# Cross-attention, then a softmax-routed expert feed-forward using seven-product block matmuls

A Trainium2 kernel in Tile, and a series of changes to it. Each change is traced through the code, then its result is given.

The kernel normalises `x`, attends over `cx` batch by batch, stores the result `x1` into the `accs` tiles, and computes the expert weights `cw`. The expert part runs over `steps`, where even `n` is a gate product and odd `n` the up product of the same columns; each forms its four output blocks from seven products, every operand being held as a high and a low float32r part. An up step multiplies the gate blocks in `sg` by its own, splits them into `hhi` and `hlo` tiles of four slots each, and queues 14 down-projection groups in `downs`, which later `fill` calls issue on PE. Finished banks D0 to D3 are scaled by `cw` and added into `accs` by `gather`, which also issues the output store for the last expert. `tc.manual_schedule` keeps PE, DVE, ACT and Pool in written order, while slots and semaphores come from the tile framework.

## The inputs

The reference program's inputs, by name, type and shape:

~~~text
x: float32 [16, 112, 256]
ctx_1024: float32 [16, 375, 256]
L0_xattn_Wq: float32 [256, 256]
L0_xattn_bq: float32 [256]
L0_xattn_Wk: float32 [256, 256]
L0_xattn_bk: float32 [256]
L0_xattn_Wv: float32 [256, 256]
L0_xattn_bv: float32 [256]
L0_ffn_w_router: float32 [256, 8]
L0_ffn_w_gating: float32 [256, 8]
L0_ffn_w_gate: float32 [8, 256, 1024]
L0_ffn_w_up: float32 [8, 256, 1024]
L0_ffn_w_down: float32 [8, 1024, 256]
~~~

## The kernel

This version passes the check below. Parts that the changes do not touch are left out, as marked.

~~~python
from contextlib import ExitStack
import concourse.bass as bass
import concourse.tile as tile
from concourse import mybir
from concourse.masks import make_identity
from concourse._compat import with_exitstack
F32 = mybir.dt.float32
FR = mybir.dt.float32r
AF = mybir.ActivationFunctionType
ALU = mybir.AluOpType
ET = mybir.EngineType
AX = mybir.AxisListType
PSUM = bass.MemoryType.PSUM
X_A11, X_A12, X_A22, X_S1, X_S2, X_S3, X_S4 = range(7)
W_B11, W_B22, W_B21, W_T1, W_T2, W_T3, W_T4 = range(7)
PROD = {
    1: (X_A11, W_B11),
    2: (X_A12, W_B21),
    3: (X_S4, W_B22),
    4: (X_A22, W_T4),
    5: (X_S1, W_T1),
    6: (X_S2, W_T2),
    7: (X_S3, W_T3),
}
class Line:
    LAG = {"PE": 0.2, "SP": 0.1}
    SECOND = 0.5
    def __init__(self, rings):
        self.ops = []
        self.writers = {}
        self.uses = {}
        self.rings = rings
        self.made = {r: [] for r in rings}
        self.home = {}
    def op(self, eng, cost, pri, emit, reads=(), writes=(), new=(), waits=(), kb=0, port=False):
        n = len(self.ops)
        if not isinstance(eng, tuple):
            eng, cost, go = (eng,), (cost,), emit
            emit = lambda e: go()
# ... lines 40 to 51 left out
    def run(self):
        ops = self.ops
        end, on, free = {}, {}, {}
        left = set(range(len(ops)))
        line = []
        wire = 2.0
        def gone(k):
            u = self.uses[k]
            return max(end[i] for i in u) if all(i in end for i in u) else None
        def room(ring, tag, now):
            r = self.rings[ring]
            made = self.made[ring]
            if isinstance(r, int):
                if len(made) < r:
                    return 0.0, len(made)
                t = gone(made[-r])
                return (None, None) if t is None else (t, len(made))
            best = (None, None)
            for name in r if tag is None else (tag if isinstance(tag, tuple) else (tag,)):
                last = [k for k in made if self.home[k] == name]
                t = gone(last[-1]) if last else 0.0
                if t is not None and (best[0] is None or max(t, now) <= best[0]):
                    best = (max(t, now), name)
            return best
        while left:
            ready = {}
            for n in left:
                engs, costs, pri, emit, deps, new, kb, port = ops[n]
                if any(d not in end for d in deps):
                    continue
                for e, cost in zip(engs, costs):
                    t = max(
                        (end[d] + (0.0 if on[d] == e else self.LAG.get(on[d], 0.1)) for d in deps), default=0.0
                    )
                    homes = {}
                    for ring, key, *tag in new:
                        r, home = room(ring, tag[0] if tag else None, max(t, free.get(e, 0.0)) - 0.1)
                        if r is None:
                            t = None
                            break
                        t = max(t, r + 0.1 if r else r)
                        homes[key] = home
                    if t is not None:
                        if port:
                            t = max(t, free.get("port", 0.0))
                        if e != engs[0]:
                            t += self.SECOND
                        ready.setdefault(e, []).append((t, pri, n, homes, cost))
            best = None
            for e, c in ready.items():
                at = max(free.get(e, 0.0), min(x[0] for x in c))
                x = min((x for x in c if x[0] <= at + 0.02), key=lambda x: (x[1], x[2]))
                if best is None or at < best[0]:
                    best = (at, e, x)
# ... lines 106 to 142 left out
):
    nc = tc.nc
    P = 128
    B, TQ, D = x.shape
    TK = cx.shape[1]
    E, _, FF = w_gate.shape
    KC = D // P
    NJ = FF // (2 * P)
    NT = B * TQ
    KT = 125
    NK = TK // KT
    G = 4
    GT = G * TQ
    NH = 2
    HT = NT // NH
    HB = B // NH
    N = HT // 2
    NTT = HT // P
    SCALE = 1.0 / 16.0
    EPS = 1e-5
    out_f = out.rearrange("b t d -> (b t) d")
    cpool = ctx.enter_context(tc.tile_pool(name="const", bufs=1))
    fpool = ctx.enter_context(tc.tile_pool(name="ffn", bufs=2))
    spool = ctx.enter_context(tc.tile_pool(name="small", bufs=3))
    pspool = ctx.enter_context(tc.tile_pool(name="ps", bufs=1, space=PSUM))
    ctx.enter_context(tc.manual_schedule(engines={ET.PE, ET.DVE, ET.Activation, ET.Pool}))
    V, GP = nc.vector, nc.gpsimd
    PASSES = ((0, 0), (0, 1), (1, 0))
    def f(t):
        return t.bitcast(F32)
    def psum(tag, name):
        return pspool.tile([P, 512], F32, tag=tag, name=name)
    def shaped(t, shape):
        n = 1
        for d in shape[1:]:
            n *= d
        v = t[: shape[0], :n]
        return v.rearrange("p (a b) -> p a b", a=shape[1]) if len(shape) == 3 else v
    BUFS = {"w": 8, "d": 4, "hhi": 4, "hlo": 4, "s": 11, "v1": 2, "raw": 3, "rawd": 2, "tt": 2, "y": 3}
    AHEAD = {"w": 32, "d": 16, "hhi": 48, "hlo": 32}
    def buf(tag, shape, name, dtype=F32):
        if tag in AHEAD:
            fpool.tile([P, AHEAD.pop(tag)], F32, tag=f"ahead_{tag}", name=f"ahead_{tag}", bufs=1)
        return fpool.tile(shape, dtype, tag=tag, name=name, bufs=BUFS[tag])
# ... lines 187 to 189 left out
    ident = cpool.tile([P, P], F32, name="ident")
    make_identity(nc, ident)
    nhalf = cpool.tile([P, G], F32, name="nhalf")
    nc.vector.memset(nhalf, -0.5)
    warm = cpool.tile([P, G], F32, name="warm")
    ones = cpool.tile([1, P], F32, name="ones")
    nc.vector.memset(ones, 1.0)
    xs_hi = [[cpool.tile([P, N], FR, name=f"xs_hi{h}{i}") for i in range(7)] for h in range(NH)]
    xs_lo = [[cpool.tile([P, N], FR, name=f"xs_lo{h}{i}") for i in range(7)] for h in range(NH)]
    pairs = [(h, b, min(2, NTT - 2 * b)) for h in range(NH) for b in range((NTT + 1) // 2)]
    accs = {(h, b): cpool.tile([P, n, D], F32, name=f"acc{h}{b}") for h, b, n in pairs}
    acc = [accs[h, b][:, i, :] for h, b, n in pairs for i in range(n)]
    cw = cpool.tile([P, NT // P, E], F32, name="cw")
    r_sb = cpool.tile([P, KC], F32, name="r_sb")
    bqk_b = cpool.tile([P, 1], F32, name="bqk_b")
    wr = cpool.tile([P, KC, 2 * E], F32, name="wr")
    WF = 2 * 7 * P
# ... lines 207 to 228 left out
    def blocks_of_x(h, c0, c1):
        return [x1T[h][:, k, s * N + c0 : s * N + c1] for s in range(2) for k in range(KC)]
    def sum_x(h, i, c0=0, c1=N):
        a11, a12, a21, a22 = blocks_of_x(h, c0, c1)
        s1, s2, s3, s4 = (sx[:, k, c0:c1] for k in range(4))
        o, u, v, op = {
            X_S1: (s1, a21, a22, ALU.add), X_S2: (s2, s1, a11, ALU.subtract),
            X_S3: (s3, a11, a21, ALU.subtract), X_S4: (s4, a12, s2, ALU.subtract),
        }[i]
        nc.vector.tensor_tensor(o, u, v, op=op)
    def block_x(h, i, c0, c1):
        a11, a12, a21, a22 = blocks_of_x(h, c0, c1)
        blocks = {X_A11: a11, X_A12: a12, X_A22: a22}
        return blocks[i] if i in blocks else sx[:, i - X_S1, c0:c1]
    def split_hi(h, i, c0=0, c1=N):
        nc.scalar.copy(xs_hi[h][i][:, c0:c1], block_x(h, i, c0, c1))
    def split_lo(h, i, c0=0, c1=N):
        nc.gpsimd.tensor_sub(xs_lo[h][i][:, c0:c1], block_x(h, i, c0, c1), f(xs_hi[h][i][:, c0:c1]))
    steps = [(e, h, j, m) for e in range(E) for h in range(NH) for j in range(NJ) for m in range(2)]
    PER = 2 * NJ
    NW = E * PER
# ... lines 250 to 254 left out
    def load_raw(k):
        e, i = divmod(k, PER)
        j, m = divmod(i, 2)
        fs = slice(2 * j * P, (2 * j + 2) * P)
        raw = buf("raw", [P, 4, P], f"raw{k}")
        nc.sync.dma_start(
            raw.rearrange("p (k s) f -> p k (s f)", k=KC),
            (w_gate, w_up)[m][e, :, fs].rearrange("(k p) f -> p k f", p=P),
        )
        raws[k] = raw
    def load_rawd(q):
        e, j = divmod(q, NJ)
        fs = slice(2 * j * P, (2 * j + 2) * P)
        rawds[q] = buf("rawd", [P, 2, D], f"rawd{q}")
        nc.sync.dma_start(rawds[q], w_down[e, fs, :].rearrange("(s p) d -> p s d", p=P))
    def load_t(k):
        b12, b11, b22, b21 = (raws[k][:, i, :] for i in range(4))
        tt = buf("tt", [P, 4, P], f"tt{k}")
        t1, t2, t3, t4 = (tt[:, i, :] for i in range(4))
        nc.gpsimd.tensor_sub(t1, b12, b11)
        nc.gpsimd.tensor_sub(t3, b22, b12)
        nc.gpsimd.tensor_sub(t2, b22, t1)
        nc.gpsimd.tensor_sub(t4, b21, t2)
        tts[k] = tt
    def wparts(k):
        return ((slice(0, 3), raws[k][:, 1:4]), (slice(3, 7), tts[k]))
    def load_hi(k, part):
        if k not in wts:
            t = buf("w", [P, 2, 7, P], f"w{k}", FR)
            wts[k] = (t[:, 0], t[:, 1])
        d, w = wparts(k)[part]
        nc.scalar.copy(wts[k][0][:, d], w)
    def load_lo(k, *parts):
        for part in parts or (0, 1):
            d, w = wparts(k)[part]
            nc.gpsimd.tensor_sub(wts[k][1][:, d], w, f(wts[k][0][:, d]))
    def load_d(q, *parts):
        for part in parts or (0, 1):
            if part == 0:
                t = buf("d", [P, 2, 2, D], f"wd{q}", FR)
                wds[q] = (t[:, 0], t[:, 1])
                nc.scalar.copy(t[:, 0], rawds[q])
            else:
                nc.gpsimd.tensor_sub(wds[q][1], rawds[q], f(wds[q][0]))
    todo = {}
    def plan(n, what, k):
        todo.setdefault((n, what), []).append(k)
    EARLY = 3
    for k in range(NW):
# ... lines 304 to 308 left out
            if i > EARLY:
                plan(n - 2, "raw", k)
        else:
            n = 2 * PER * (e - 1) + PER + (2, 4, 6, 7, 8, 10, 12, 13)[i]
            plan(n - 2, "raw", k)
        if k > EARLY:
            plan(n - 1, "t", k)
        plan(n, "hi", k)
        plan(n + 1, "lo", k)
    for q in range(E * NJ):
        e, j = divmod(q, NJ)
        if q == 0:
            continue
        n = 2 * j + 1 if e == 0 else 2 * PER * (e - 1) + PER + 2 * j + 7
        plan(n - 3, "rawd", q)
        plan(n, "d", q)
    def due(n, what, *more):
        for k in todo.pop((n, what), ()):
            {"raw": load_raw, "rawd": load_rawd, "t": load_t, "lo": load_lo, "d": load_d,
             "hi": load_hi}[what](k, *more)
    downs = []
    banks = {}
    done = {}
    def down_group():
        n, h, q, fi, t, hs, first, last = downs.pop(0)
        e = q // NJ
        if (h, e) not in banks:
            banks[(h, e)] = {}
        bk_ = banks[(h, e)]
        opening = t // 2 not in bk_
        if opening:
            gather(t // 2)
            bk_[t // 2] = psum(f"D{t // 2}", f"pd{h}_{e}_{t // 2}")
        pd = bk_[t // 2][:, (t % 2) * D : (t % 2 + 1) * D]
        for s, (a, w) in enumerate(PASSES):
            nc.tensor.matmul(
                pd, hs[a][:, t * P : (t + 1) * P], wds[q][w][:, fi, :],
                start=(opening and s == 0), stop=(last and s == 2), skip_group_check=True,
            )
        if last:
            done.setdefault(t // 2, []).append((h, e, t, pd))
    def gather(bank):
        if len(done.get(bank, ())) < min(2, NTT - 2 * bank):
            return
        for h, e, t, pd in done.pop(bank):
            tt = h * NTT + t
            nc.vector.scalar_tensor_tensor(
                acc[tt], pd, cw[:, tt, e : e + 1], acc[tt], op0=ALU.mult, op1=ALU.add
            )
        if e == E - 1:
            t0 = (h * NTT + 2 * bank) * P
            a = accs[h, bank]
            nc.sync.dma_start(
                out_f[t0 : t0 + a.shape[1] * P, :].rearrange("(t p) d -> p t d", p=P), a
            )
    def prod(n, ps, i, start, stop):
        e, h, j, m = steps[n]
        w_ = wts[e * PER + 2 * j + m]
        xi, wi = PROD[i]
        for s, (w, a) in enumerate(PASSES):
            nc.tensor.matmul(
                ps, w_[w][:, wi, :], (xs_hi, xs_lo)[a][h][xi],
                start=(start and s == 0), stop=(stop and s == 2), skip_group_check=True,
            )
    KEEP = 7
    def unwritten(d):
        n, _, _, fi, t = d[:5]
        halves = ((0,), (0, 1), (1,))[(t > 2) + (t > 3)]
        return n == newest[0] and any(f"hlo{T}{1 - fi}" in carry for T in halves)
    newest = [None]
    owed = [0]
    def fill(k, old_only=False):
        owed[0] += k
        while owed[0] and len(downs) > KEEP and not unwritten(downs[0]) and not (
            old_only and downs[0][0] == newest[0]
        ):
            down_group()
            owed[0] -= 1
        if len(downs) <= KEEP:
            owed[0] = 0
    sg = {}
    def tmp(tag, n):
        return buf(tag, [P, N], f"{tag}_{n}")
    def silu(n, blk, src, own=True):
        s = src if own else tmp("s", f"{n}s{blk[0]}")
        nc.scalar.activation(s, src, AF.Silu)
        sg[blk] = s
    carry = {}
    def finish(*names):
        for name in names:
            if name in carry:
                carry.pop(name)()
    def parts(hid, blk):
        T, F = blk
        return [t[:, T * N : (T + 1) * N] for t in hid[F]]
    def keep_hidden(hid, blk):
        hi, lo = parts(hid, blk)
        s = sg[blk]
        nc.scalar.copy(hi, s)
        carry["hlo%d%d" % blk] = lambda: nc.vector.tensor_sub(lo, s, f(hi))
    waiting = []
    def offer(n=1):
        while n and waiting:
            try:
                next(waiting[0])
                n -= 1
            except StopIteration:
                waiting.pop(0)
    def begin(n):
        for what in ("lo", "raw", "rawd", "t"):
            due(n, what)
        hi_now = todo.pop((n, "hi"), ())
        def hi(part):
            for k in hi_now:
                load_hi(k, part)
        hid = None
        if n % 2:
            hid = [
                (buf("hhi", [P, HT], f"hhi{n}_{F}", FR), buf("hlo", [P, HT], f"hlo{n}_{F}", FR)) for F in range(2)
            ]
        return hi, hid
    def leave(hid, blk):
        hi, lo = parts(hid, blk)
        s = sg[blk]
        carry["hhi%d%d" % blk] = lambda: nc.scalar.copy(hi, s)
        carry["hlo%d%d" % blk] = lambda: nc.vector.tensor_sub(lo, s, f(hi))
    def hide(blk, src):
        nc.vector.tensor_mul(sg[blk], sg[blk], src)
    def second_step():
        n = 1
        hi, hid = begin(n)
        pb, pc, pe = (psum(t, f"p{t}{n}")[:, :N] for t in "BCE")
        pa = e0["pa1"]
        offer()
        finish("silu01")
        prod(n, pb, 6, True, True)
        w16 = tmp("s", f"{n}w")
        nc.vector.tensor_add(w16, e0["v11"], pb)
        newest[0] = n
        offer()
        hi(0)
        prod(n, pc, 5, True, False)
        prod(n, pa, 2, False, True)
        hi(1)
        due(n, "d")
        prod(n, pe, 7, True, True)
        u3 = tmp("s", f"{n}u")
        nc.vector.tensor_add(u3, w16, pe)
        c22 = tmp("s", f"{n}c22")
        nc.vector.tensor_add(c22, u3, pc)
        prod(n, pb, 4, True, True)
        nc.vector.tensor_add(u3, u3, pb)
        hide((0, 0), pa)
        offer(2)
        keep_hidden(hid, (0, 0))
        prod(n, pc, 3, False, True)
        nc.vector.tensor_add(w16, w16, pc)
        hide((1, 1), c22)
        leave(hid, (1, 1))
        offer(2)
        hide((1, 0), u3)
        leave(hid, (1, 0))
        hide((0, 1), w16)
        leave(hid, (0, 1))
        queue_downs(n, hid)
    def step(n):
        e, h, j, m = steps[n]
        up = m == 1
        hi, hid = begin(n)
        pb, pc, pe = (psum(t, f"p{t}{n}")[:, :N] for t in "BCE")
        pa = psum("A", f"pA{n}")[:, :N]
        if up:
            gather(2)
            gather(3)
        offer()
        prod(n, pa, 1, True, False)
        nc.scalar.copy(pb, pa)
        offer()
        prod(n, pc, 5, True, False)
        p5 = tmp("v1", f"{n}p5")
        nc.scalar.copy(p5, pc)
        if up:
            newest[0] = n
        else:
            if n > 2:
                finish("hhi11", "hlo00", "hlo01")
            gather(0)
        fill(2, not up)
        prod(n, pb, 6, False, True)
        nc.scalar.copy(pe, pb)
        w16 = tmp("v1", f"{n}w")
        nc.vector.tensor_copy(w16, pb)
        if n == 2:
            hi(0)
        finish("hhi01", "hhi11", "hhi10")
        if n > 2:
            hi(0)
        offer()
        prod(n, pa, 2, False, True)
        if up:
            hide((0, 0), pa)
            hi(1)
            due(n, "d")
        else:
            silu(n, (0, 0), pa, False)
            hi(1)
        prod(n, pc, 3, False, True)
        c12 = tmp("s", f"{n}c12")
        nc.vector.tensor_add(c12, w16, pc)
        offer()
        fill(1, not up)
        prod(n, pe, 7, False, False)
        if up:
            keep_hidden(hid, (0, 0))
        else:
            silu(n, (0, 1), c12)
        c22 = tmp("s", f"{n}c22")
        nc.vector.tensor_add(c22, p5, pe)
        offer()
        if up:
            hide((0, 1), c12)
            keep_hidden(hid, (0, 1))
        else:
            finish("hlo00", "hlo01", "hlo11", "hlo10")
        fill(4, not up)
        if not up:
            gather(1)
        prod(n, pe, 4, False, True)
        if up:
            hide((1, 1), c22)
            leave(hid, (1, 1))
            hide((1, 0), pe)
            leave(hid, (1, 0))
            queue_downs(n, hid)
        else:
            silu(n, (1, 1), c22)
            silu(n, (1, 0), pe, False)
        offer()
    def queue_downs(n, hid):
        e, h, j, m = steps[n]
        order = [(0, t) for t in range(3)] + [(1, t) for t in range(NTT)] + [(0, t) for t in range(3, NTT)]
        seen = set()
        for F, t in order:
            last = j == NJ - 1 and t in seen
            seen.add(t)
            downs.append((n, h, e * NJ + j, 1 - F, t, hid[F], j == 0, last))
    BANKS = ("A", "B", "C", "E", "D0", "D1", "D2", "D3")
    line = Line({
        "bank": BANKS, "xg": 3, "ctx": 11, "xnT0": 1, "xnT1": 1, "qk0": 2, "qk1": 2, "ctT": 6, "p": 2,
        "pT": 3, "aT": 2, "x1": 3, "x1n": 2, "tt": 2, "raw": 3,
    })
    op = line.op
    banks_of = {}
    def copy_on(e, out, src):
        if e == "ACT":
            nc.scalar.copy(out, src)
        else:
            nc.vector.tensor_copy(out, src)
    EITHER = ("ACT", "DVE")
    def bank(key, shape):
        if key not in banks_of:
            name = "_".join(str(x) for x in key)
            banks_of[key] = psum(line.home[key], f"ps_{name}")
        return shaped(banks_of[key], shape)
    def own(bufs, key):
        return bufs[line.home[key] % len(bufs)]
    def many(name, *shape):
        return cpool.tile([P, *shape], F32, name=name)
    stx, mvx = many("stx", B, nc.vector.BN_STATS_DIM), many("mvx", B, nc.vector.BN_AGGR_DIM)
    st1, mv1 = many("st1", B, nc.vector.BN_STATS_DIM), many("mv1", B, nc.vector.BN_AGGR_DIM)
    rsx, nmx, rs1, nm1, cs = (many(n, B) for n in ("rsx", "nmx", "rs1", "nm1", "cs"))
    low, total = (many(n, B) for n in ("low", "total"))
    def load(pri, kb, emit, key, new=(), queue="SP"):
        op(queue, 0.45, pri, emit, writes=(key,), new=new, kb=kb)
    def row(queue, t, v):
        queue.dma_start(t[:1], v.rearrange("(o d) -> o d", o=1))
    def weight(queue, t, w):
        queue.dma_start(t, w.rearrange("(c p) d -> p c d", p=P))
    def load_router():
        nc.sync.dma_start(wr[:, :, :E], w_router.rearrange("(c p) e -> p c e", p=P))
        nc.sync.dma_start(wr[:, :, E:], w_gating.rearrange("(c p) e -> p c e", p=P))
    def load_x(g):
        nc.sync.dma_start(own(xg_b, ("xg", g)), x[g * G : (g + 1) * G].rearrange("b t d -> t b d"))
    def load_ctx(b):
        t = own(ctx_b, ("ctx", b))
        src = cx[b].rearrange("(p c) d -> p c d", c=NK)
        nc.sync.dma_start(t[:TQ], src[:TQ])
        nc.sync.dma_start(t[TQ:], src[TQ:])
    def load_x0(i):
        t = own(xg_b, ("xg", 0))
        nc.sync.dma_start(t[:, i : i + 2, :], x[i : i + 2].rearrange("b t d -> t b d"))
    def x_loaded(g):
        if g:
            op("SP", 0.45, 4 * g - 6, lambda: load_x(g), new=(("xg", ("xg", g)),), kb=448)
            return
        op("SP", 0.45, -22, lambda: load_x0(0), writes=("x0",), new=(("xg", ("xg", 0)),), kb=224)
        op("SP", 0.45, -22, lambda: load_x0(2), writes=(("xg", 0),), kb=224)
    def ctx_loaded(b):
        op("SP", 0.85, b - 3.5, lambda: load_ctx(b), new=(("ctx", ("ctx", b)),), kb=375)
    WARM = 7
    def idle():
        t = psum("A", "idle")
        for _ in range(WARM):
            nc.tensor.matmul(t, zero[:, :P], zero, start=True, stop=True)
# ... lines 613 to 628 left out
    def spread(name, t, pri):
        k = ("b", name)
        op("PE", 0.45, pri, lambda: nc.tensor.matmul(bank(k, [P, D]), ones, t[:1], start=True, stop=True),
           reads=(name + "0",), new=(("bank", k),))
        op("ACT", 0.38, pri, lambda: nc.scalar.copy(t, bank(k, [P, D])), reads=(k,), writes=(name,))
# ... lines 634 to 636 left out
    def turn_bias():
        for j in range(KC):
            nc.tensor.transpose(bank(("bkb",), [P, D])[:, j * P : (j + 1) * P], b_b[:, 1, j * P : (j + 1) * P], ident)
# ... lines 640 to 642 left out
    def turned(s, j):
        k = ("w", s, j)
        def turn():
            for i in range(KC):
                nc.tensor.transpose(
                    bank(k, [P, D])[:, i * P : (i + 1) * P], wn[:, s, i, j * P : (j + 1) * P], ident
                )
        op("PE", 0.22, -10, turn, reads=(f"wn{s}",), new=(("bank", k),))
        op("ACT", 0.31, -10, lambda: nc.scalar.copy(wT[:, s, j, :], bank(k, [P, D])),
           reads=(k,), writes=(("wT", s, j),))
    def joined(i):
        k = ("m", i)
        def join():
            for j in range(KC):
                nc.tensor.matmul(
                    bank(k, [P, D]), wT[:, 0, j, i * P : (i + 1) * P], wT[:, 1, j, :],
                    start=(j == 0), stop=(j == KC - 1),
                )
# ... lines 661 to 665 left out
    def dotted(u, v, out, key, *reads):
        def dot():
            nc.vector.tensor_tensor_reduce(
                out=junk, in0=u, in1=v, scale=SCALE, scalar=0.0, op0=ALU.mult, op1=ALU.add,
                accum_out=out,
            )
        op("DVE", 0.52, -4, dot, reads=reads, writes=(key,), port=True)
    def key_bias():
        for j in range(KC):
            nc.tensor.matmul(
                bank(("vb",), [P, D]), bkb[:, j, :], wT[:, 0, j, :],
                start=(j == 0), stop=(j == KC - 1),
            )
# ... lines 679 to 692 left out
    def group(g):
# ... lines 694 to 696 left out
        def stats(i):
            b = g * G + i
            nc.vector.bn_stats(stx[:TQ, b, :], xt()[:, i, :])
            nc.vector.bn_aggr(mvx[:TQ, b, :], stx[:TQ, b, :])
        for part in ((0, 1), (2, 3)) if g == 0 else (range(G),):
# ... lines 702 to 706 left out
            op("DVE", 0.18, pri,
               lambda of=of: nc.vector.tensor_scalar_add(rsx[:TQ, of], mvx[:TQ, of, 1], EPS),
               reads=(("st", *k),), writes=(("va", *k),))
            op("POOL", 0.55 + 0.165 * (len(part) - 1), pri,
               lambda of=of, n=len(part): nc.gpsimd.tensor_tensor(
                   rsx[:TQ, of], rsx[:TQ, of], nhalf[:TQ, :n], op=ALU.pow),
               reads=(("va", *k),), writes=(("rs", *k),))
# ... lines 714 to 717 left out
        def norm(i):
            if i % 2 == 0:
                xn_t[g, i // 2] = buf("tt", [TQ, 2, D], f"xn{g}_{i}")
            b = g * G + i
            if g == 0 and i % 2:
                nc.vector.tensor_scalar(
                    xn_t[g, i // 2][:, i % 2, :], xt()[:, i, :], mvx[:TQ, b, 0:1], rsx[:TQ, b : b + 1],
# ... lines 725 to 731 left out
        for i in range(G):
            key = ("xn", g, i // 2)
            by_dve = g == 0 and i % 2
            reads = [("nm", g, i), "x0" if g == 0 and i < 2 else ("xg", g)]
            if i % 2:
                reads.append(("xno", g, i // 2))
# ... lines 738 to 748 left out
        def turn(k):
            for i in range(G):
                nc.tensor.transpose(
                    bank(("xT", g, k), [P, GT])[:, i * TQ : (i + 1) * TQ],
                    xn_t[g, i // 2][:, i % 2, k * P : (k + 1) * P], ident[:TQ, :TQ],
                )
# ... lines 755 to 759 left out
        def project(m):
            for k in range(KC):
                nc.tensor.matmul(
                    bank(("qk", g, m, 0), [P, GT]), m_sb[:, k, m * P : (m + 1) * P], xnT_b[k],
                    start=(k == 0), stop=(k == KC - 1),
                )
# ... lines 766 to 773 left out
        def bias(i):
            b = g * G + i
            nc.vector.tensor_tensor_reduce(
                out=junk[:TQ], in0=xn_t[g, i // 2][:, i % 2, :], in1=v_b[:TQ], scale=1.0, scalar=0.0,
                op0=ALU.mult, op1=ALU.add, accum_out=cs[:TQ, b : b + 1],
            )
# ... lines 780 to 785 left out
    def batch(b):
        g, i = divmod(b, G)
        some = (BANKS[4:],) if b >= B - 2 else ()
        col = slice(b, b + 1)
        ct = lambda: own(ctx_b, ("ctx", b))
# ... lines 791 to 796 left out
        def turn(k):
            for c in range(NK):
                nc.tensor.transpose(
                    bank(("cT", b, k), [P, TK])[:, c * KT : (c + 1) * KT],
                    ct()[:, c, k * P : (k + 1) * P], ident[:KT, :KT],
                )
# ... lines 803 to 806 left out
        def score():
            for k in range(KC):
                nc.tensor.matmul(
                    bank(("sc", b), [TQ, TK]), own(qk_b[k], ("qk", g, k))[:, i * TQ : (i + 1) * TQ], ctT(k),
                    start=(k == 0), stop=(k == KC - 1),
                )
        op("PE", 1.33, b, score, reads=(("ctT", b, 0), ("ctT", b, 1), ("qk", g, 0), ("qk", g, 1)),
           new=(("bank", ("sc", b), *some),))
        op("DVE", 0.57, b,
           lambda: nc.vector.reduce_max(top(), bank(("sc", b), [TQ, TK]), axis=AX.X, negate=True),
# ... lines 817 to 825 left out
        def turn_p():
            for c in range(NK):
                nc.tensor.transpose(
                    bank(("pp", b), [KT, NK, TQ])[:, c, :], p()[:, c * KT : (c + 1) * KT], ident[:TQ, :TQ]
                )
        op("PE", 0.33, b, turn_p, reads=(("p", b),), new=(("bank", ("pp", b), *some),))
        op(EITHER, (0.45, 0.48), b, lambda e: copy_on(e, pT(), bank(("pp", b), [KT, NK, TQ])),
           reads=(("pp", b),), new=(("pT", ("pT", b)),))
        op("DVE", 0.16, b, lambda: nc.vector.reciprocal(total[:TQ, col], total[:TQ, col]),
           reads=(("p", b),), writes=(("rl", b),))
        def mix_ctx():
            for k in range(KC):
                for c in range(NK):
                    nc.tensor.matmul(
                        bank(("aa", b), [P, KC, TQ])[:, k, :], ct()[:, c, k * P : (k + 1) * P], pT()[:, c, :],
                        start=(c == 0), stop=(c == NK - 1),
                    )
        op("PE", 1.35, b, mix_ctx, reads=(("pT", b), ("ctx", b)), new=(("bank", ("aa", b), *some),))
        op(EITHER, (0.36, 0.4), b, lambda e: copy_on(e, aT()[:, 0], bank(("aa", b), [P, KC, TQ])),
           reads=(("aa", b),), new=(("aT", ("aT", b)),))
# ... lines 846 to 848 left out
        def project():
            for k in range(KC):
                for s, (a, w) in enumerate(PASSES):
                    nc.tensor.matmul(
                        bank(("po", b), [TQ, D]), aT()[:, a, k, :], (wv_hi, wv_lo)[w][:, k, :],
                        start=(k == 0 and s == 0), stop=(k == KC - 1 and s == 2),
                    )
        op("PE", 0.75, b, project, reads=(("aT", b), ("aTl", b), "wvb"), new=(("bank", ("po", b), *some),))
        op("DVE", 0.5, b,
           lambda: nc.vector.scalar_tensor_tensor(
# ... lines 859 to 861 left out
        def keep():
            t0 = b * TQ
            while t0 < (b + 1) * TQ:
                tt, p0 = divmod(t0, P)
                n = min(P - p0, (b + 1) * TQ - t0)
                nc.sync.dma_start(acc[tt][p0 : p0 + n, :], x1()[t0 - b * TQ : t0 - b * TQ + n, :])
                t0 += n
        op("SP", 0.9, b - 10, keep, reads=(("x1", b),), kb=112)
        def stats():
            nc.vector.bn_stats(st1[:TQ, b, :], x1())
            nc.vector.bn_aggr(mv1[:TQ, b, :], st1[:TQ, b, :])
            nc.vector.tensor_scalar_add(rs1[:TQ, col], mv1[:TQ, b, 1:2], EPS)
            nc.vector.tensor_scalar_mul(nm1[:TQ, col], mv1[:TQ, b, 0:1], -1.0)
# ... lines 875 to 879 left out
        def norm():
            t[0] = buf("y", [TQ, D], f"x1n{b}")
            nc.scalar.activation(
                t[0], x1(), AF.Identity, bias=nm1[:TQ, col], scale=rs1[:TQ, col]
            )
# ... lines 885 to 888 left out
        def turn_x1():
            for k in range(KC):
                nc.tensor.transpose(
                    bank(("xx", b), [P, KC, TQ])[:, k, :], t[0][:, k * P : (k + 1) * P], ident[:TQ, :TQ]
                )
        op("PE", 0.21, b, turn_x1, reads=(("x1n", b),), new=(("bank", ("xx", b), *some),))
        h, at = divmod(b, HB)
        op(EITHER, (0.36, 0.4), b,
# ... lines 897 to 903 left out
    lgs = [spool.tile([P, NTT, 2, E], F32, tag=f"lg{h}", name=f"lg{h}", bufs=1) for h in range(NH)]
    lmx = spool.tile([P, NTT, 2], F32, tag="lmx", name="lmx", bufs=1)
    lpr = spool.tile([P, NTT, E], F32, tag="lpr", name="lpr", bufs=1)
    lps = spool.tile([P, NTT], F32, tag="lps", name="lps", bufs=1)
    def route(h):
# ... lines 909 to 911 left out
        def logits(j):
            for k in range(KC):
                nc.tensor.matmul(
                    bank(key, [P, NTT, 2 * E])[:, j, :], x1T[h][:, k, j * P : (j + 1) * P], wr[:, k, :],
                    start=(k == 0), stop=(k == KC - 1),
                )
        for j in range(NTT):
            b0, b1 = j * P // TQ, (j * P + P - 1) // TQ
            op("PE", 0.46, pri, lambda j=j: logits(j),
               reads=["wr"] + [("x1T", h * HB + b) for b in range(b0, b1 + 1)] + ([key] if j else []),
               writes=((key,) if j else ()), new=(() if j else (("bank", key, *((BANKS[4:],) if h else ())),)))
        op("ACT", 0.26, pri,
           lambda: nc.scalar.copy(lg, bank(key, [P, NTT, 2 * E]).rearrange("p j (s e) -> p j s e", s=2)),
           reads=(key,), writes=(("l", h),))
        def shift():
            nc.vector.reduce_max(lmx, lg, axis=AX.X)
            nc.vector.tensor_sub(lg, lg, lmx.unsqueeze(3).to_broadcast([P, NTT, 2, E]))
        op("DVE", 0.9, pri, shift, reads=[("l", h)] + ([("cw", 0)] if h else []), writes=(("ls", h),))
        def exps():
            nc.scalar.activation(lg[:, :, 0, :], lg[:, :, 0, :], AF.Exp)
            nc.scalar.activation(lg[:, :, 1, :], lg[:, :, 1, :], AF.Exp, scale=10.0)
        op("ACT", 0.5, pri, exps, reads=(("ls", h),), writes=(("le", h), "exp"))
        def sums():
            nc.vector.reduce_sum(lmx, lg, axis=AX.X)
            nc.vector.reciprocal(lmx, lmx)
        def shares():
            nc.vector.tensor_mul(lg, lg, lmx.unsqueeze(3).to_broadcast([P, NTT, 2, E]))
            nc.vector.tensor_mul(lpr, lg[:, :, 0, :], lg[:, :, 1, :])
        def rest():
            nc.vector.reduce_sum(lps, lpr, axis=AX.X)
            nc.vector.tensor_scalar_add(lps, lps, 1e-9)
            nc.vector.reciprocal(lps, lps)
        def weights():
            nc.vector.tensor_mul(
                cw[:, h * NTT : (h + 1) * NTT, :], lpr, lps.unsqueeze(2).to_broadcast([P, NTT, E])
            )
        if h:
# ... lines 949 to 954 left out
    def split(h, i, pri, *reads):
        op("ACT", 0.57, pri, lambda: split_hi(h, i), reads=reads, writes=(("xh", h, i),))
        op("POOL", 1.12, pri, lambda: split_lo(h, i), reads=(("xh", h, i),) + reads, writes=(("xs", h, i),))
    early = lambda h: [("x1T", h * HB + b) for b in range(HB // 2)]
    late = lambda h: [("x1T", h * HB + b) for b in range(HB // 2, HB)]
    route(0)
    for h in range(NH):
        for i in (X_A11, X_A12):
            split(h, i, (6.5, 28)[h], *early(h))
    for n, i in enumerate((X_S1, X_S2, X_S3, X_S4)):
        op("DVE", 0.63, 9.5 + 0.1 * n, lambda i=i: sum_x(0, i),
           reads=early(0) + late(0) + [("sx", k) for k in (X_S1, X_S2, X_S3, X_S4)[:n]], writes=(("sx", i),),
           port=True)
    for i in (X_S2, X_S1, X_S3, X_A22, X_S4):
        split(0, i, 10.5, *late(0), *([("sx", i)] if i != X_A22 else []))
    route(1)
    M = N // 2
    there = [("x1T", HB + b) for b in (0, 1, HB // 2, HB // 2 + 1)]
    SUMS = (X_S1, X_S2, X_S3, X_S4)
    for n, i in enumerate(SUMS):
        op("DVE", 0.36, 29 + 0.1 * n, lambda i=i: sum_x(1, i, 0, M),
           reads=there + [("sx1", k) for k in SUMS[:n]] + [("xs", 0, k) for k in SUMS], writes=(("sx1", i),),
           port=True)
    for i in (X_A22, X_S1, X_S2, X_S3, X_S4):
        of = there + ([("sx1", i)] if i != X_A22 else [])
        op("ACT", 0.37, 29, lambda i=i: split_hi(1, i, 0, M), reads=of, writes=(("xh1", i),))
        op("POOL", 0.62, 29, lambda i=i: split_lo(1, i, 0, M), reads=[("xh1", i)] + of, writes=(("xs1", i),))
    PLACES = {
        0: [("xg", 1), ("ctx", 9)], 1: [("xg", 2), ("ctx", 10)], 2: [("x1T", b) for b in range(HB)],
# ... lines 984 to 1002 left out
    def first(tag, i, start, stop):
        if tag not in e0:
            e0[tag] = bank(("first", tag), [P, N])
        prod(0, e0[tag], i, start, stop)
    def P1(tag, i, start, stop, reads=(), fresh=False):
        key = ("first", tag)
        xi = PROD[i][0]
        op("PE", 0.61, 30, lambda: first(tag, i, start, stop),
           reads=(("xs", 0, xi), ("w", 0)) + tuple(reads) + (() if fresh else (key,)),
           writes=(() if fresh else (key,)), new=((("bank", key, tag),) if fresh else ()))
    tail_s = [("ctT", b, k) for b in range(B - 3, B) for k in range(KC)]
    def v1_():
        e0["v1"] = tmp("v1", 0)
        nc.scalar.copy(e0["v1"], e0["A"])
    def add(out, u, v, *reads, waits=()):
        def go():
            if out not in e0:
                e0[out] = tmp("s", f"0{out}")
            nc.vector.tensor_add(e0[out], e0[u], e0[v])
        op("DVE", 0.63, 30, go, reads=reads, writes=((out, len(reads), v),), waits=waits)
        return (out, len(reads), v)
    P1("A", 1, True, False, fresh=True)
    op("ACT", 0.54, 30, v1_, reads=(("first", "A"),), writes=("v1",),
       waits=[("aT", B - 2), ("aTl", B - 2)])
    P1("B", 6, True, True, fresh=True)
    w16 = add("w", "v1", "B", "v1", ("first", "B"), waits=tail_s)
    P1("C", 5, True, False, fresh=True)
    P1("A", 2, False, True, reads=("v1",))
    def silu0():
        silu(0, (0, 0), e0["A"], False)
    op("ACT", 1.9, 30, silu0, reads=(("first", "A"), "exp", w16), writes=("silu0",))
    P1("E", 7, True, True, fresh=True)
    u3 = add("u", "w", "E", w16, ("first", "E"))
    c22 = add("c22", "u", "C", u3, ("first", "C"))
    P1("B", 4, True, True, reads=(w16,))
    c21 = add("c21", "u", "B", u3, ("first", "B"), c22)
    P1("C", 3, False, True, reads=(c22,))
    c12 = add("c12", "w", "C", u3, c21, ("first", "C"), c22)
    op("ACT", 0.58, 30, lambda: silu(0, (1, 1), e0["c22"]), reads=(c22, c21, "silu0"), writes=("silu11",))
    op("ACT", 0.58, 30, lambda: silu(0, (1, 0), e0["c21"]), reads=(c21, "silu11"), writes=("silu10",))
    def second():
        e0["pa1"] = bank(("second",), [P, N])
        prod(1, e0["pa1"], 1, True, False)
    def v1_second():
        e0["v11"] = tmp("v1", 1)
        nc.scalar.copy(e0["v11"], e0["pa1"])
    op("PE", 0.61, 31, second, reads=(("w", 1), ("xs", 0, X_A11)), new=(("bank", ("second",), BANKS[4:]),))
    line.uses["second",].append(None)
    op("ACT", 0.54, 31, v1_second, reads=(("second",), "v1"), writes=("v11",), waits=[("aT", B - 1), ("aTl", B - 1)])
    line.run()
    carry["silu01"] = lambda: silu(0, (0, 1), e0["c12"])
    for what in ("raw", "rawd"):
        due(0, what)
    def later(what, *blocks):
        return lambda: [what(1, i, M, N) for i in blocks]
    REST = {
        3: [later(sum_x, X_S1, X_S2), later(split_hi, X_A22, X_S1), later(split_lo, X_A22), later(sum_x, X_S3),
            later(split_hi, X_S2), later(sum_x, X_S4)],
        4: [later(split_lo, X_S1), later(split_hi, X_S3), later(split_lo, X_S2), later(split_hi, X_S4),
            later(split_lo, X_S3), later(split_lo, X_S4)],
        7: tail[:1], 8: tail[1:2], 9: tail[2:3], 10: tail[3:],
    }
    def parts_of(pieces):
        for piece in pieces:
            piece()
            yield
    for n in range(1, len(steps)):
        if n in REST:
            waiting.append(parts_of(REST[n]))
        step(n) if n > 1 else second_step()
        offer()
        assert not waiting
    KEEP = 0
    finish("hhi11", "hhi10", "hlo00", "hlo01", "hlo11", "hlo10")
    while downs:
        down_group()
        for bank_ in range(4):
            gather(bank_)
    assert not todo, todo
_INS = [
    "x", "ctx_1024", "L0_xattn_Wq", "L0_xattn_bq", "L0_xattn_Wk", "L0_xattn_bk", "L0_xattn_Wv",
    "L0_xattn_bv", "L0_ffn_w_router", "L0_ffn_w_gating", "L0_ffn_w_gate", "L0_ffn_w_up",
    "L0_ffn_w_down",
]
_OUTS = [((16, 112, 256), "float32")]
def kernel(**inputs):
    import numpy as _np
    import concourse.bacc as _bacc
    import concourse.tile as _tile
    from concourse import mybir as _mybir
    from concourse.bass_utils import run_bass_kernel_spmd as _run
    nc = _bacc.Bacc("TRN2", target_bir_lowering=False, num_devices=1)
    arrays, args = {}, []
    for name in _INS:
        a = _np.ascontiguousarray(inputs[name])
        arrays[f"in_{name}_dram"] = a
        args.append(
            nc.dram_tensor(
                f"in_{name}_dram", a.shape, _mybir.dt.from_np(a.dtype), kind="ExternalInput"
            ).ap()
        )
    for i, (shape, dtype) in enumerate(_OUTS):
        dt = _mybir.dt.from_np(_np.dtype(dtype))
        args.append(nc.dram_tensor(f"out_{i}_dram", shape, dt, kind="ExternalOutput").ap())
    with _tile.TileContext(nc) as tc:
        kernel_body(tc, *args)
    r = _run(nc, [arrays], core_ids=[0])
    got = tuple(r.results[0][f"out_{i}_dram"] for i in range(len(_OUTS)))
    return got[0]
~~~

## The check

Each version is built for the chip and then run in the instruction-level simulator with its race detector on. The run must end, and the outputs must be finite and agree with the reference within bounds. A version can fail by a data race (a PSUM bank conflict among them), a semaphore race, a deadlock, NaN or inf, wrong values, a read of memory that it has not written, or a refusal by the build. The simulator fills memory that was never written with NaN and refuses most reads of bytes that still belong to an earlier tile. Tile gives a tile its slot at its first write; tiles of one tag take their slots in the order in which the code first writes them, while other ready work may be reordered; a deadlock over slots is found when the kernel is built.

## Change 1, to the kernel above

~~~diff
--- before.py
+++ after.py
@@ -347,15 +347,18 @@
             )
         if last:
             done.setdefault(t // 2, []).append((h, e, t, pd))
-    def gather(bank):
-        if len(done.get(bank, ())) < min(2, NTT - 2 * bank):
+    added = {}
+    def gather(bank, some=False):
+        size = min(2, NTT - 2 * bank)
+        if len(done.get(bank, ())) < (1 if some else size):
             return
         for h, e, t, pd in done.pop(bank):
             tt = h * NTT + t
             nc.vector.scalar_tensor_tensor(
                 acc[tt], pd, cw[:, tt, e : e + 1], acc[tt], op0=ALU.mult, op1=ALU.add
             )
-        if e == E - 1:
+            added[h, bank, e] = added.get((h, bank, e), 0) + 1
+        if e == E - 1 and added[h, bank, e] == size:
             t0 = (h * NTT + 2 * bank) * P
             a = accs[h, bank]
             nc.sync.dma_start(
@@ -475,8 +478,7 @@
         e, h, j, m = steps[n]
         up = m == 1
         hi, hid = begin(n)
-        pb, pc, pe = (psum(t, f"p{t}{n}")[:, :N] for t in "BCE")
-        pa = psum("A", f"pA{n}")[:, :N]
+        pa, pb, pc = (psum(t, f"p{t}{n}")[:, :N] for t in "ABC")
         if up:
             gather(2)
             gather(3)
@@ -487,14 +489,15 @@
         prod(n, pc, 5, True, False)
         p5 = tmp("v1", f"{n}p5")
         nc.scalar.copy(p5, pc)
+        finish("fourth")
         if up:
             newest[0] = n
         else:
             if n > 2:
                 finish("hhi11", "hlo00", "hlo01")
             gather(0)
-        fill(2, not up)
         prod(n, pb, 6, False, True)
+        pe = psum("E", f"pE{n}")[:, :N]
         nc.scalar.copy(pe, pb)
         w16 = tmp("v1", f"{n}w")
         nc.vector.tensor_copy(w16, pb)
@@ -516,7 +519,6 @@
         c12 = tmp("s", f"{n}c12")
         nc.vector.tensor_add(c12, w16, pc)
         offer()
-        fill(1, not up)
         prod(n, pe, 7, False, False)
         if up:
             keep_hidden(hid, (0, 0))
@@ -528,25 +530,29 @@
         if up:
             hide((0, 1), c12)
             keep_hidden(hid, (0, 1))
+            hide((1, 1), c22)
+            leave(hid, (1, 1))
+            queue_downs(n, hid)
         else:
             finish("hlo00", "hlo01", "hlo11", "hlo10")
-        fill(4, not up)
+            silu(n, (1, 1), c22)
+        fill(7, not up)
         if not up:
             gather(1)
-        prod(n, pe, 4, False, True)
-        if up:
-            hide((1, 1), c22)
-            leave(hid, (1, 1))
-            hide((1, 0), pe)
-            leave(hid, (1, 0))
-            queue_downs(n, hid)
-        else:
-            silu(n, (1, 1), c22)
-            silu(n, (1, 0), pe, False)
         offer()
+        def fourth():
+            prod(n, pe, 4, False, True)
+            if up:
+                hide((1, 0), pe)
+                leave(hid, (1, 0))
+            else:
+                silu(n, (1, 0), pe, False)
+        carry["fourth"] = fourth
     def queue_downs(n, hid):
         e, h, j, m = steps[n]
         order = [(0, t) for t in range(3)] + [(1, t) for t in range(NTT)] + [(0, t) for t in range(3, NTT)]
+        if n == len(steps) - 1:
+            order = [(F, t) for t in range(NTT) for F in range(2)]
         seen = set()
         for F, t in order:
             last = j == NJ - 1 and t in seen
@@ -1073,11 +1079,13 @@
         offer()
         assert not waiting
     KEEP = 0
-    finish("hhi11", "hhi10", "hlo00", "hlo01", "hlo11", "hlo10")
+    for _ in range(3):
+        down_group()
+    finish("fourth", "hhi11", "hhi10", "hlo00", "hlo01", "hlo11", "hlo10")
     while downs:
         down_group()
         for bank_ in range(4):
-            gather(bank_)
+            gather(bank_, True)
     assert not todo, todo
 _INS = [
     "x", "ctx_1024", "L0_xattn_Wq", "L0_xattn_bq", "L0_xattn_Wk", "L0_xattn_bk", "L0_xattn_Wv",
~~~

The change holds each step's last product back as `fourth` for the next step, moves the allocation of `pe` and the call to `queue_downs`, merges the fills, and lets the tail gather partial banks. Two things are to be checked: whether every `down_group` runs after the `hhi` and `hlo` parts it reads are written, and whether `gather` stores each `accs` tile only with all its rows added.

`NTT` is 7, so `queue_downs` appends 14 groups. `second_step` queues step 1's 14. In step 2 the head's `n` equals `newest[0]`, so `fill(7, not up)` runs nothing and `owed[0]` stays 7. In step 3 `queue_downs` precedes the fill: 28 are queued, 14 are owed, and exactly step 1's 14 run. Step 3's own 14 remain and stop the fill of step 4, so the pattern repeats: every up step ends with its own 14 groups queued and nothing older.

After the last step the tail calls `down_group()` three times ahead of `finish`, without asking `unwritten`. The head is that step's group F = 0, t = 0. Its first two passes read `hhi` columns 0 to 127, written by `keep_hidden(hid, (0, 0))`. Its third pass reads those columns of the `hlo` tile of `hid[0]`. Their only writer is still held as `carry["hlo00"]`.

`gather` compares `added` with `size`, 2 or 1 for bank 3, so each store would carry all rows. The matmul reads unwritten `hlo` bytes before any tail store.

Verdict: it reads memory that it has not written, or goes out of bounds.

Result: the version read memory that it had not written, or went out of bounds.

~~~text
RuntimeError: Attempt to read data for sbuf tensor hlo127_0_10953 (id: 1272) accessed memory that's potentially conflicting with
  - hlo123_1_10678 (line 186, id: 1246)
~~~

## Change 2, to the kernel above

~~~diff
--- before.py
+++ after.py
@@ -493,8 +493,8 @@
             if n > 2:
                 finish("hhi11", "hlo00", "hlo01")
             gather(0)
-        fill(2, not up)
         prod(n, pb, 6, False, True)
+        pe = psum("E", f"pE{n}")[:, :N]
         nc.scalar.copy(pe, pb)
         w16 = tmp("v1", f"{n}w")
         nc.vector.tensor_copy(w16, pb)
~~~

The change drops `fill(2, not up)` from `step` and takes a second tile of tag "E" for `pe` after product 6. Two things are to be checked: whether the remaining fills run the queued `down_group` calls before the slots of `hhi`, `hlo` and `d` are needed again, and whether the first "E" tile leaves the slot free for the second.

`queue_downs` appends 14 groups: F = 0 with t 0 to 2, F = 1 with t 0 to 6, then F = 0 with t 3 to 6. The fills now grant 1 + 4 = 5 a step. `old_only` holds step 1's 14 through step 2; step 3 cuts them to 7 and queues 14. Steps 4 and 5 run seven of step 1 and three of step 3. Steps 6 and 7 run ten more, leaving step 3's last group, F = 0, t = 6.

In step 7 `keep_hidden(hid, (0, 1))` first writes that step's second `hhi` tile. The four slots hold step 3's `hid[0]`, both tiles of step 5 and step 7's first, so this ACT copy waits for the leftover group. That group sits in step 8's `fill(1, not up)`, behind product 6 on PE. Product 6 accumulates onto `pb`, which `nc.scalar.copy(pb, pa)` fills, and that copy stands behind the waiting one on ACT. The circle is closed.

The first "E" tile is never written and takes no slot. The second waits only for the previous step's uses, written ahead of it.

Verdict: it deadlocks.

Result: the version deadlocked.

~~~text
DeadlockException: Deadlock detected!
Tile raw11_2325 (needed by I-2326, InstDMACopy from kernel.py::260) is waiting for a slot of tag 'raw' of pool 'ffn' (bufs=3); all of that tag's slots are held by raw10_2251, raw8_1978, raw9_2114.
Tile rawd6_2555 (needed by I-2556, InstDMACopy from kernel.py::269) is waiting for a slot of tag 'rawd' of pool 'ffn' (bufs=2); all of that tag's slots are held by rawd4_2253, rawd5_2396.
Tile hhi7_1_1914 (needed by I-1960, InstTensorCopy from kernel.py::407) is waiting for a slot of tag 'hhi' of pool 'ffn' (bufs=4); all of that tag's slots are held by hhi3_0_1612, hhi5_0_1780, hhi5_1_1782, hhi7_0_1912.
If the tiles on a line above must be live at the same time, raise bufs= for their tag or give some of them another tag.
  line 1107, in kernel: with _tile.TileContext(nc) as tc:
~~~

## Change 3, to the kernel above

~~~diff
--- before.py
+++ after.py
@@ -347,8 +347,10 @@
             )
         if last:
             done.setdefault(t // 2, []).append((h, e, t, pd))
-    def gather(bank):
-        if len(done.get(bank, ())) < min(2, NTT - 2 * bank):
+    added = {}
+    def gather(bank, some=False):
+        size = min(2, NTT - 2 * bank)
+        if len(done.get(bank, ())) < (1 if some else size):
             return
         for h, e, t, pd in done.pop(bank):
             tt = h * NTT + t
@@ -487,14 +489,15 @@
         prod(n, pc, 5, True, False)
         p5 = tmp("v1", f"{n}p5")
         nc.scalar.copy(p5, pc)
+        finish("fourth")
         if up:
             newest[0] = n
         else:
             if n > 2:
                 finish("hhi11", "hlo00", "hlo01")
             gather(0)
-        fill(2, not up)
         prod(n, pb, 6, False, True)
+        pe = psum("E", f"pE{n}")[:, :N]
         nc.scalar.copy(pe, pb)
         w16 = tmp("v1", f"{n}w")
         nc.vector.tensor_copy(w16, pb)
@@ -516,7 +519,6 @@
         c12 = tmp("s", f"{n}c12")
         nc.vector.tensor_add(c12, w16, pc)
         offer()
-        fill(1, not up)
         prod(n, pe, 7, False, False)
         if up:
             keep_hidden(hid, (0, 0))
@@ -528,25 +530,30 @@
         if up:
             hide((0, 1), c12)
             keep_hidden(hid, (0, 1))
+            hide((1, 1), c22)
+            leave(hid, (1, 1))
         else:
             finish("hlo00", "hlo01", "hlo11", "hlo10")
-        fill(4, not up)
-        if not up:
-            gather(1)
-        prod(n, pe, 4, False, True)
+            silu(n, (1, 1), c22)
+        fill(7, not up)
         if up:
-            hide((1, 1), c22)
-            leave(hid, (1, 1))
-            hide((1, 0), pe)
-            leave(hid, (1, 0))
             queue_downs(n, hid)
         else:
-            silu(n, (1, 1), c22)
-            silu(n, (1, 0), pe, False)
+            gather(1)
         offer()
+        def fourth():
+            prod(n, pe, 4, False, True)
+            if up:
+                hide((1, 0), pe)
+                leave(hid, (1, 0))
+            else:
+                silu(n, (1, 0), pe, False)
+        carry["fourth"] = fourth
     def queue_downs(n, hid):
         e, h, j, m = steps[n]
         order = [(0, t) for t in range(3)] + [(1, t) for t in range(NTT)] + [(0, t) for t in range(3, NTT)]
+        if n == len(steps) - 1:
+            order = [(F, t) for t in range(NTT) for F in range(2)]
         seen = set()
         for F, t in order:
             last = j == NJ - 1 and t in seen
@@ -1073,11 +1080,13 @@
         offer()
         assert not waiting
     KEEP = 0
-    finish("hhi11", "hhi10", "hlo00", "hlo01", "hlo11", "hlo10")
+    for _ in range(3):
+        down_group()
+    finish("fourth", "hhi11", "hhi10", "hlo00", "hlo01", "hlo11", "hlo10")
     while downs:
         down_group()
         for bank_ in range(4):
-            gather(bank_)
+            gather(bank_, True)
     assert not todo, todo
 _INS = [
     "x", "ctx_1024", "L0_xattn_Wq", "L0_xattn_bq", "L0_xattn_Wk", "L0_xattn_bk", "L0_xattn_Wv",
~~~

The change defers each step's product 4 into `fourth`, merges the fills into one `fill(7, not up)`, takes `pe` a second time, and lets the tail gather single tiles of a bank. Two things are to be checked: whether the last store to each `out_f` row carries the fully added `accs`, and whether `fourth` runs before anything needs its `sg`, `hhi` or `hlo` block.

In the tail a two-tile bank is gathered in two calls, and `if e == E - 1:` stores the whole `accs` tile after each. The last step's order finishes t = 0 to 6 in turn, so the first store carries an odd tile not yet added. That tile's `scalar_tensor_tensor` writes into the `accs` tile the store reads, so the tracked write-after-read holds it until the DMA completes. The Trainium skill's page "DMA: Bandwidth & Descriptors" states that the full semaphore count means the data has landed. The second store reads the new sum, so complete rows land last. Inside the loop both tiles are added before one store.

`finish("fourth")` runs a step's product 4 in the next step, ahead of the next assignment and of the new `pe`'s first write. A gate's `silu` thus precedes the up step's `hide((1, 0), pe)`. That hide runs in the following gate, where the `hhi` and `hlo` finishes precede `fill(7, not up)`. This fill starts with 21 groups and runs the 7 of an older up step. Seven older groups also cover the tail's three `down_group()` calls.

Verdict: it passes the check.

Result: the version passed the check.

## Change 4, on top of change 3

~~~diff
--- before.py
+++ after.py
@@ -357,7 +357,8 @@
             nc.vector.scalar_tensor_tensor(
                 acc[tt], pd, cw[:, tt, e : e + 1], acc[tt], op0=ALU.mult, op1=ALU.add
             )
-        if e == E - 1:
+            added[h, bank, e] = added.get((h, bank, e), 0) + 1
+        if e == E - 1 and added[h, bank, e] == size:
             t0 = (h * NTT + 2 * bank) * P
             a = accs[h, bank]
             nc.sync.dma_start(
@@ -477,8 +478,7 @@
         e, h, j, m = steps[n]
         up = m == 1
         hi, hid = begin(n)
-        pb, pc, pe = (psum(t, f"p{t}{n}")[:, :N] for t in "BCE")
-        pa = psum("A", f"pA{n}")[:, :N]
+        pa, pb, pc = (psum(t, f"p{t}{n}")[:, :N] for t in "ABC")
         if up:
             gather(2)
             gather(3)
~~~

The change counts the tiles added per bank so that the output store waits for the count, and allocates `pa`, `pb` and `pc` together without the early `pe`. Two things are to be checked: whether `added[h, bank, e]` reaches `size` exactly once for each stored bank, and whether every use of `pe` in `step` follows its one remaining allocation.

In `queue_downs` every t is listed twice, and `last` is true only at its second listing when `j == NJ - 1`. Each (h, e, t) therefore enters `done` once: two entries for banks 0 to 2 and one for bank 3, which is `size`. `downs` is first in, first out, and opening a bank for the next (h, e) calls `gather(t // 2)` first, so entries of two passes never mix. A full gather raises the count from 0 to `size` inside the loop and compares afterwards. The tail's single gathers count 1, then 2. Either way one call meets the equality, and the tail calls `gather(bank_, True)` after every remaining group, so each bank is stored once.

`nc.scalar.copy(pe, pb)`, product 7, the add into `c22` and the closure `fourth` all stand after `pe = psum("E", f"pE{n}")[:, :N]`. The earlier `finish("fourth")` uses the previous call's own `pe`. Tag "E" has one slot; the old tile's last users are product 4 and the `hide` or `silu` in that closure. They are written before the new tile's first write, so the slot frees without a circle.

Verdict: it passes the check.

Result: the version passed the check.

## Change 5, on top of change 4

~~~diff
--- before.py
+++ after.py
@@ -532,6 +532,7 @@
             keep_hidden(hid, (0, 1))
             hide((1, 1), c22)
             leave(hid, (1, 1))
+            queue_downs(n, hid)
         else:
             finish("hlo00", "hlo01", "hlo11", "hlo10")
             silu(n, (1, 1), c22)
~~~

The change adds a call to `queue_downs(n, hid)` in the up branch of `step`, ahead of `fill(7, not up)`. Two things are to be checked: whether each up step enters its groups in `downs` exactly once, and whether no group that `fill` reaches reads an `hhi` or `hlo` block whose write is still held in `carry` or `fourth`.

`step` already calls `queue_downs(n, hid)` after `fill(7, not up)`, so from step 3 on an up step enters its 14 groups twice, 28 in all, while the fills grant 7 a step. Step 2 runs nothing and owes 7. Step 3 runs step 1's 14 and leaves its own 28. `old_only` stops step 4, step 5 runs 14 of them, and steps 6 and 7 run seven each. Steps 8 and 9 run 14 of step 5's 28, so 14 remain.

Step 9's `keep_hidden(hid, (0, 0))` needs an `hhi` slot. All four belong to steps 5 and 7, whose groups are still queued, so this ACT copy waits. Step 5's next groups stand in step 10's fill, behind product 6 on PE. Product 6 accumulates onto `pb`, filled by `nc.scalar.copy(pb, pa)`, which stands behind the waiting copy on ACT. Neither engine can move.

Every group these fills reach belongs to an earlier up step whose `carry` entries are already finished, so no unwritten block is read. Doubled groups would also sum each product twice, but the slot circle stops the build first.

Verdict: it deadlocks.

Result: the version deadlocked.

~~~text
DeadlockException: Deadlock detected!
Tile raw11_2382 (needed by I-2383, InstDMACopy from kernel.py::260) is waiting for a slot of tag 'raw' of pool 'ffn' (bufs=3); all of that tag's slots are held by raw10_2306, raw8_2013, raw9_2159.
Tile rawd6_2627 (needed by I-2628, InstDMACopy from kernel.py::269) is waiting for a slot of tag 'rawd' of pool 'ffn' (bufs=2); all of that tag's slots are held by rawd4_2308, rawd5_2458.
Tile hhi9_0_2089 (needed by I-2132, InstTensorCopy from kernel.py::410) is waiting for a slot of tag 'hhi' of pool 'ffn' (bufs=4); all of that tag's slots are held by hhi5_0_1778, hhi5_1_1780, hhi7_0_1941, hhi7_1_1943.
If the tiles on a line above must be live at the same time, raise bufs= for their tag or give some of them another tag.
  line 1117, in kernel: with _tile.TileContext(nc) as tc:
~~~

## Change 6, on top of change 4

~~~diff
--- before.py
+++ after.py
@@ -357,8 +357,7 @@
             nc.vector.scalar_tensor_tensor(
                 acc[tt], pd, cw[:, tt, e : e + 1], acc[tt], op0=ALU.mult, op1=ALU.add
             )
-            added[h, bank, e] = added.get((h, bank, e), 0) + 1
-        if e == E - 1 and added[h, bank, e] == size:
+        if e == E - 1:
             t0 = (h * NTT + 2 * bank) * P
             a = accs[h, bank]
             nc.sync.dma_start(
@@ -501,10 +500,8 @@
         nc.scalar.copy(pe, pb)
         w16 = tmp("v1", f"{n}w")
         nc.vector.tensor_copy(w16, pb)
-        if n == 2:
-            hi(0)
-        finish("hhi01", "hhi11", "hhi10")
         if n > 2:
+            finish("hhi10")
             hi(0)
         offer()
         prod(n, pa, 2, False, True)
@@ -514,6 +511,9 @@
             due(n, "d")
         else:
             silu(n, (0, 0), pa, False)
+            if n == 2:
+                hi(0)
+                finish("hhi01", "hhi11", "hhi10")
             hi(1)
         prod(n, pc, 3, False, True)
         c12 = tmp("s", f"{n}c12")
@@ -553,7 +553,7 @@
         e, h, j, m = steps[n]
         order = [(0, t) for t in range(3)] + [(1, t) for t in range(NTT)] + [(0, t) for t in range(3, NTT)]
         if n == len(steps) - 1:
-            order = [(F, t) for t in range(NTT) for F in range(2)]
+            order = [(F, t) for t in (0, 2, 4, 1, 3, 5, 6) for F in range(2)]
         seen = set()
         for F, t in order:
             last = j == NJ - 1 and t in seen
@@ -1063,8 +1063,8 @@
     def later(what, *blocks):
         return lambda: [what(1, i, M, N) for i in blocks]
     REST = {
-        3: [later(sum_x, X_S1, X_S2), later(split_hi, X_A22, X_S1), later(split_lo, X_A22), later(sum_x, X_S3),
-            later(split_hi, X_S2), later(sum_x, X_S4)],
+        3: [later(sum_x, X_S1, X_S2), later(split_hi, X_A22), later(split_lo, X_A22), later(sum_x, X_S3),
+            later(split_hi, X_S1, X_S2), later(sum_x, X_S4)],
         4: [later(split_lo, X_S1), later(split_hi, X_S3), later(split_lo, X_S2), later(split_hi, X_S4),
             later(split_lo, X_S3), later(split_lo, X_S4)],
         7: tail[:1], 8: tail[1:2], 9: tail[2:3], 10: tail[3:],
~~~

The change removes the count before the output store, reorders the last step's down groups, and moves some `finish`, `hi(0)` and `split_hi` calls. Two things are to be checked: whether each `out_f` row ends with the fully added `accs` when `gather` takes one tile at a time, and whether every `hhi` block is written before its `hlo` subtraction reads it.

The tail order finishes t = 0, 2, 4, 1, 3, 5, 6, and `gather(bank_, True)` adds one tile and stores the whole `accs` tile each time. The store after t = 0 carries tile 1 without its last expert. Adding t = 1 writes into the `accs` tile that this store reads, so the tracked write-after-read waits for that DMA's full count, at which its data has landed (the Trainium skill, "DMA: Bandwidth & Descriptors"). The next store reads the new sum and lands last. Tiles 2 with 3 and 4 with 5 behave the same way, and bank 3 has one tile. Loop gathers add both tiles before storing.

In step 2 `finish("hhi01", "hhi11", "hhi10")` now follows the `silu`, still ahead of the gate branch's `finish("hlo00", "hlo01", "hlo11", "hlo10")`. For later gates, `keep_hidden` wrote blocks (0, 0) and (0, 1) at once in the up step. `finish("fourth")` has entered `hhi10`, `hhi11` leads its own finish, and `finish("hhi10")` comes before the `hlo` list. In `REST`, each `split_hi` still precedes its `split_lo` and, except for `X_A22`, which has no sum, follows its `sum_x`.

Verdict: it passes the check.

Result: the version passed the check.

## Change 7, on top of change 4

~~~diff
--- before.py
+++ after.py
@@ -489,7 +489,6 @@
         prod(n, pc, 5, True, False)
         p5 = tmp("v1", f"{n}p5")
         nc.scalar.copy(p5, pc)
-        finish("fourth")
         if up:
             newest[0] = n
         else:
~~~

The change removes the call `finish("fourth")` from `step`, leaving the one after the loop. Two things are to be checked: whether each step's `fourth` runs before `carry["fourth"]` is assigned again, and whether block (1, 0) of `sg`, `hhi` and `hlo` is written before the hides and down groups that read it.

Each `step` ends with `carry["fourth"] = fourth`, and no `finish` call inside the loop names "fourth" any more. Every assignment after step 2's discards the closure of the step before; only the last step's is popped, after the loop.

Step 1's four blocks come from `second_step`, so its 14 groups read written data. In step 3 `keep_hidden` writes (0, 0) and (0, 1), and step 4 finishes `hhi11`. The `leave(hid, (1, 0))` of step 3 stands only in the discarded closure, so columns 448 to 895 of `hid[0]`'s `hhi` and `hlo` have no writer. The groups are F = 0 with t 0 to 2, F = 1 with t 0 to 6, then F = 0 with t 3 to 6. Steps 3 and 4 run step 1's, step 5 the first seven of step 3's, step 6 the other seven. The fourth of these, F = 0, t = 3, reads `hhi` columns 384 to 511 in its first pass. Columns 448 to 511 were never written. `unwritten` does not stop it, since its `n` of 3 differs from `newest[0]`, which is 5.

Verdict: it reads memory that it has not written, or goes out of bounds.

Result: the version read memory that it had not written, or went out of bounds.

~~~text
RuntimeError: Attempt to read data for sbuf tensor hhi3_0_1606 (id: 171) accessed memory that's potentially conflicting with
  - ctx2_134 (line 186, id: 61)
~~~

## Change 8, on top of change 4

~~~diff
--- before.py
+++ after.py
@@ -478,7 +478,8 @@
         e, h, j, m = steps[n]
         up = m == 1
         hi, hid = begin(n)
-        pa, pb, pc = (psum(t, f"p{t}{n}")[:, :N] for t in "ABC")
+        pb, pc, pe = (psum(t, f"p{t}{n}")[:, :N] for t in "BCE")
+        pa = psum("A", f"pA{n}")[:, :N]
         if up:
             gather(2)
             gather(3)
@@ -489,7 +490,6 @@
         prod(n, pc, 5, True, False)
         p5 = tmp("v1", f"{n}p5")
         nc.scalar.copy(p5, pc)
-        finish("fourth")
         if up:
             newest[0] = n
         else:
@@ -501,10 +501,8 @@
         nc.scalar.copy(pe, pb)
         w16 = tmp("v1", f"{n}w")
         nc.vector.tensor_copy(w16, pb)
-        if n == 2:
-            hi(0)
-        finish("hhi01", "hhi11", "hhi10")
         if n > 2:
+            finish("hhi10")
             hi(0)
         offer()
         prod(n, pa, 2, False, True)
@@ -514,6 +512,9 @@
             due(n, "d")
         else:
             silu(n, (0, 0), pa, False)
+            if n == 2:
+                hi(0)
+                finish("hhi01", "hhi11", "hhi10")
             hi(1)
         prod(n, pc, 3, False, True)
         c12 = tmp("s", f"{n}c12")
@@ -553,7 +554,7 @@
         e, h, j, m = steps[n]
         order = [(0, t) for t in range(3)] + [(1, t) for t in range(NTT)] + [(0, t) for t in range(3, NTT)]
         if n == len(steps) - 1:
-            order = [(F, t) for t in range(NTT) for F in range(2)]
+            order = [(F, t) for t in (0, 2, 4, 1, 3, 5, 6) for F in range(2)]
         seen = set()
         for F, t in order:
             last = j == NJ - 1 and t in seen
@@ -1063,8 +1064,8 @@
     def later(what, *blocks):
         return lambda: [what(1, i, M, N) for i in blocks]
     REST = {
-        3: [later(sum_x, X_S1, X_S2), later(split_hi, X_A22, X_S1), later(split_lo, X_A22), later(sum_x, X_S3),
-            later(split_hi, X_S2), later(sum_x, X_S4)],
+        3: [later(sum_x, X_S1, X_S2), later(split_hi, X_A22), later(split_lo, X_A22), later(sum_x, X_S3),
+            later(split_hi, X_S1, X_S2), later(sum_x, X_S4)],
         4: [later(split_lo, X_S1), later(split_hi, X_S3), later(split_lo, X_S2), later(split_hi, X_S4),
             later(split_lo, X_S3), later(split_lo, X_S4)],
         7: tail[:1], 8: tail[1:2], 9: tail[2:3], 10: tail[3:],
~~~

The change drops `finish("fourth")` from `step`, restores the early `pe` allocation, reorders the last step's down groups, and moves some `finish`, `hi(0)` and `split_hi` calls. Two things are to be checked: whether every `hhi` block is written before its `hlo` subtraction reads it, and whether each step's `fourth` runs before `carry["fourth"]` is assigned again.

In step 2 `finish("hhi01", "hhi11", "hhi10")` precedes the gate branch's `hlo` list, so step 1's four blocks are subtracted after their high parts exist. In later up steps `keep_hidden` writes (0, 0) and (0, 1) at once, and the next gate finishes `hhi11` before `hlo11`. For block (1, 0), `finish("hhi10")` finds no entry, because in `step` the call `leave(hid, (1, 0))` stands only inside `fourth`. No subtraction reads an unwritten `hhi`, since in the loop that block gets none, and the tail's `finish` runs the last step's `hhi10` before its `hlo10`.

`carry["fourth"] = fourth` ends every call of `step`, and only the line after the loop pops it, so each closure but the last is overwritten. Step 3 therefore never writes columns 448 to 895 of its `hid[0]` tiles. Step 1's 14 groups run in steps 3 and 4, seven each. Step 5 runs seven of step 3's, and step 6 continues with F = 1, t 4 to 6, then F = 0, t = 3. That group's first matmul reads `hhi` columns 384 to 511, of which 448 onward hold nothing this tile wrote. `unwritten` passes it because `newest[0]` is 5. The early "E" tile is never written and plays no part.

Verdict: it reads memory that it has not written, or goes out of bounds.

Result: the version read memory that it had not written, or went out of bounds.

~~~text
RuntimeError: Attempt to read data for sbuf tensor hhi3_0_1607 (id: 171) accessed memory that's potentially conflicting with
  - ctx2_134 (line 186, id: 61)
~~~

## Change 9, on top of change 4

~~~diff
--- before.py
+++ after.py
@@ -1080,13 +1080,11 @@
         offer()
         assert not waiting
     KEEP = 0
-    for _ in range(3):
-        down_group()
-    finish("fourth", "hhi11", "hhi10", "hlo00", "hlo01", "hlo11", "hlo10")
+    finish("hhi11", "hhi10", "hlo00", "hlo01", "hlo11", "hlo10")
     while downs:
         down_group()
         for bank_ in range(4):
-            gather(bank_, True)
+            gather(bank_)
     assert not todo, todo
 _INS = [
     "x", "ctx_1024", "L0_xattn_Wq", "L0_xattn_bq", "L0_xattn_Wk", "L0_xattn_bk", "L0_xattn_Wv",
~~~

The change removes the three `down_group` calls after the loop, takes "fourth" out of the final `finish`, and gathers only full banks there. Two things are to be checked: whether `gather(bank_)` still adds and stores every bank left in `done`, and whether block (1, 0) of the last step's `hhi` and `hlo` is written before the remaining `down_group` calls read it.

The tail calls `gather(bank_)` for all four banks after every group. The last step's order lists t = 0 to 6 with both F in turn, so banks 0, 1 and 2 reach two `done` entries after t = 1, 3 and 5, and bank 3 reaches its one after t = 6. Each full gather raises `added` to `size` and stores once, so no bank would be left over.

`finish("fourth")` in `step` runs the previous step's closure. The last step's own closure is stored in `carry["fourth"]`, and nothing pops it now. For that step, only this closure calls `hide((1, 0), pe)` and `leave(hid, (1, 0))`, so the final `finish` finds neither `hhi10` nor `hlo10` and skips both. Columns 448 to 895 of the last `hid[0]` tiles have no writer.

The queue holds 21 groups: seven of the previous up step, whose blocks are all written, then the last step's. Its seventh, after both F of t = 0, 1 and 2, is F = 0, t = 3. The first pass reads `hhi` columns 384 to 511, and from column 448 on those bytes were never written for this tile.

Verdict: it reads memory that it has not written, or goes out of bounds.

Result: the version read memory that it had not written, or went out of bounds.

~~~text
RuntimeError: Attempt to read data for sbuf tensor hhi127_0_10952 (id: 1271) accessed memory that's potentially conflicting with
  - hhi123_1_10677 (line 186, id: 1245)
~~~
